# A change to a kernel

A Trainium2 kernel in raw Bass. Each change is traced through the code before it is run; then its result is given, and at the end why.

## The inputs

From the reference program:

~~~python
kernel_name = 'mk_flamingo_gated_d1_seqx_r4_92a3e9'
~~~

The reference program's inputs, by name, type and shape:

~~~text
x: float32 [16, 128, 1024]
ctx_4096: float32 [16, 128, 1024]
g_xattn: float32 [1]
g_ffn: float32 [1]
L0_xattn_Wq: float32 [128, 128]
L0_xattn_bq: float32 [128]
L0_xattn_Wk: float32 [128, 128]
L0_xattn_bk: float32 [128]
L0_xattn_Wv: float32 [128, 128]
L0_xattn_bv: float32 [128]
L0_xattn_Wo: float32 [128, 128]
L0_xattn_bo: float32 [128]
L0_ffn_gate_w: int32 [1024, 3584]
L0_ffn_gate_z: int32 [8, 3584]
L0_ffn_gate_s: float32 [8, 3584]
L0_ffn_up_w: int32 [1024, 3584]
L0_ffn_up_z: int32 [8, 3584]
L0_ffn_up_s: float32 [8, 3584]
L0_ffn_down_w: int32 [3584, 1024]
L0_ffn_down_z: int32 [28, 1024]
L0_ffn_down_s: float32 [28, 1024]
~~~

## The kernel

This version passes the check below. Parts that the changes do not touch are left out, as marked.

~~~python
import concourse.bass as bass
from concourse import mybir
from contextlib import ExitStack
def flamingo_layer(nc, x_in, ctx_in, g_xattn, g_ffn, WqT, bq, WkT, bk, WvT, bv, WoT, bo,
                   gate_w, gate_z, gate_s, up_w, up_z, up_s, down_w, down_z, down_s, out):
    fp32, fp16, bf16, i32 = mybir.dt.float32, mybir.dt.float16, mybir.dt.bfloat16, mybir.dt.int32
    ALU, ACT, AX = mybir.AluOpType, mybir.ActivationFunctionType, mybir.AxisListType
    P = 128
    B, C, T = x_in.shape
    HEADS, WIN = 8, 16
    HD = C // HEADS
    PAD = WIN // 2
    QB = 32
    KW = QB + WIN
    NJ = T // QB
    HG = 4
    GC = HG * HD
    S = 4
    JQ = NJ // S
    JJ = P // QB
    JG = JQ // JJ
    HALF = 512
    EPS = 1e-5
    MASKED = -1e30
    VW = P // QB
    NV = T // P
    F = gate_w.shape[1]
    NK = T // P
    SC = 2
    NC = F // (P * SC)
    ROWS = B * C
    TB = 1024
    NT = ROWS // TB
    TT = TB // P
    NQT = NT * SC
    QU = 3 * NK
    NU = NQT * QU
    QG = 2 * NK
    QS = QG - 2
    NCT = T // P
    LAG = NK + 3
    FIRST_LATE = NQT * NK - LAG
    LATE_DVE = (FIRST_LATE + 2, FIRST_LATE + 5, FIRST_LATE + 9, FIRST_LATE + 10)
    D_DVE = (2, 7)
    XS = 256.0
    KH = NK // 2
    NGU = 4 * SC
    ND = 2 * SC
    NPC = NGU + ND
    ctx = ExitStack()
    with ctx:
        def sb(name, shape, dt, stack=ctx):
            return stack.enter_context(nc.sbuf_tensor(name, shape, dt))
        def sem(name):
            return ctx.enter_context(nc.semaphore(name))
        xT = sb("xT", [P, B, 2, NK, P], fp16)
        ident = sb("ident", [P, P], fp32)
        gates = sb("gates", [P, 2], fp32)
        tanh_g = sb("tanh_g", [P, 2], fp32)
        scales = sb("scales", [P, F // P, 3, NK], fp32)
        scale = sb("scale", [P, 2, SC, 3, NK], fp32)
        def as_rows(b, n=1):
            return xT[:, b:b + n].rearrange("p b h k r -> p (b h k r)").bitcast(fp32)
        def columns(n):
            return as_rows(TT, TT).rearrange("p (b t) -> p b t", b=TT)[:, :, n * P:(n + 1) * P]
# ... lines 66 to 92 left out
        rows.append(sb("row3", [P, T], fp32, att))
# ... lines 94 to 96 left out
        on = as_rows(B - 1).rearrange("p (n c) -> p n c", c=C)
# ... lines 98 to 109 left out
        v_pad = xr[:, C:2 * C].bitcast(fp16).rearrange("p (h a d) -> p h a d", a=2, d=HD)
        V_MOVES = 16 * 2 * (VW + 2)
        def halves_of_p(buf):
            at = p_hl[:, buf, 0:2 * JQ * 2 * KW].rearrange("p (x h k) -> p x h k", h=2, k=KW)
            return at[:, :, 0, :], at[:, :, 1, :]
        def slot_of(j):
            return j % VW * NV + j // VW
        def sums_at(n):
            at = JQ * KW + JG * HEADS * (n % 2)
            return bank[4][:, 0:JG * HEADS] if n == S * B - 1 else score[0][:, at:at + JG * HEADS]
        att.close()
        raw_w = sb("raw_w", [P, 2, KH, P], i32)
        raw_z = sb("raw_z", [P, 2, KH, P], i32)
        w_int = sb("w_int", [P, 2, SC, 2, NK, P], fp16)
        d_int = sb("d_int", [P, 2, SC, T], fp16)
        acc = sb("acc", [P, 2, 2, TB], fp32)
        h_hi = sb("h_hi", [P, 2, TB], fp16)
        h_lo = sb("h_lo", [P, 2, TB], fp16)
        d_part = sb("d_part", [P, 2, TB], fp32)
        oacc = sb("oacc", [P, NCT, NT, TB], fp32)
        row_dram = nc.dram_tensor("rows_after_attention", (B, P, T), fp32, kind="Internal").ap()
        pair = [ctx.enter_context(nc.psum_tensor(f"bank{n}", [P, 2, HALF], fp32)) for n in range(4)]
        bank = [pair[n // 2][:, n % 2, :] for n in range(8)]
        proj, score, mixed = (bank[0], bank[1], bank[7]), bank[2:4], bank[6]
        turned = [half[:, :].bitcast(fp16) for half in bank[4:6]]
        all_scores = pair[1][:, :, 0:JQ * KW].rearrange("p n (j k) -> p n j k", k=KW)
        all_mixed = mixed[:, 0:JG * HEADS * 2 * HD].rearrange("p (x a d) -> p x a d", a=2, d=HD)
        wv_loaded, wk_loaded, wq_loaded, wo_loaded = (
            sem("wv_loaded"), sem("wk_loaded"), sem("wq_loaded"), sem("wo_loaded"))
        bias_loaded, bv_loaded, gates_loaded = sem("bias_loaded"), sem("bv_loaded"), sem("gates_loaded")
        zeroed, consts_made, masks_made, gates_ready = (
            sem("zeroed"), sem("consts_made"), sem("masks_made"), sem("gates_ready"))
        km_zeroed = [sem("km0_zeroed"), sem("km1_zeroed")]
        bias_turned, bias_summed, bias_ready = sem("bias_turned"), sem("bias_summed"), sem("bias_ready")
        pad_hi, pad_lo, pad_placed = sem("pad_hi"), sem("pad_lo"), sem("pad_placed")
        x_loaded = [sem("even_x_loaded"), sem("odd_x_loaded")]
        ctx_loaded, k_moved, v_placed, row_kept = sem("ctx_loaded"), sem("k_moved"), sem("v_placed"), sem("row_kept")
        eps_added, root_taken = [sem("eps_added"), sem("eps2_added")], [sem("root_taken"), sem("root2_taken")]
        stats_done, mv_done, shift_done, x_normed = (
            sem("stats_done"), sem("mv_done"), sem("shift_done"), sem("x_normed"))
        stats2_done, mv2_done, shift2_done, row_normed = (
            sem("stats2_done"), sem("mv2_done"), sem("shift2_done"), sem("row_normed"))
        residual_set = sem("residual_set")
        projected, high_taken, emptied_proj = sem("projected"), sem("high_taken"), sem("emptied_proj")
        scores_ready, max_ready, shifted, probs_ready, p_hi, p_lo = (
            sem("scores_ready"), sem("max_ready"), sem("shifted"), sem("probs_ready"), sem("p_hi"), sem("p_lo"))
        probs_turned, pT_ready, mix_ready = sem("probs_turned"), sem("pT_ready"), sem("mix_ready")
        sums_ready, sums_inverted, mix_taken, normalized, turned_back = (
            sem("sums_ready"), sem("sums_inverted"), sem("mix_taken"), sem("normalized"), sem("turned_back"))
        s_loaded, s_turned, s_kept = sem("s_loaded"), sem("s_turned"), sem("s_kept")
        raw_loaded = [sem("raw0_loaded"), sem("raw1_loaded")]
        zero_taken, w_cast, scale_ready = sem("zero_taken"), sem("w_cast"), sem("scale_ready")
        unit_ready, acc_started, summed, silu_ready, hid_ready, h_hi_ready, h_lo_ready = (
            sem("unit_ready"), sem("acc_started"), sem("summed"), sem("silu_ready"), sem("hid_ready"),
            sem("h_hi_ready"), sem("h_lo_ready"))
        down_ready, d_summed, d_scaled, d_added = (
            sem("down_ready"), sem("d_summed"), sem("d_scaled"), sem("d_added"))
        row_back = [sem(f"rows_of_block{t}_back") for t in range(NT)]
        out_turned, out_ready = sem("out_turned"), sem("out_ready")
        stored, oacc_zeroed = sem("stored"), sem("oacc_zeroed")
        def tasks_of(b, s):
            v, k, q = ([(kind, b + 1, n) for n in range(2)] if b + 1 < B else [] for kind in "vkq")
            t, o = ([(kind, b - 1, n) for n in range(2)] if b else [] for kind in "to")
            x = [("x", b - 2, 0)] if b >= 2 else []
            x_end = [("x", b - 3, 1)] if b >= 3 else []
            return ((x_end, k[:1], k[1:]), (q[:1], q[1:], t[:1]), (v[:1], v[1:], t[1:]), (x, o[:1], o[1:]))[s]
        first_tasks = [(kind, 0, n) for kind in "kqv" for n in range(2)]
        end_tasks = [("x", B - 3, 1), ("t", B - 1, 0)]
        last_tasks = [("t", B - 1, 1)] + [(kind, b, n) for kind, b in (("x", B - 2), ("o", B - 1), ("x", B - 1))
                                          for n in range(2)]
        tasks = first_tasks + [t for b in range(B) for s in range(S) for part in tasks_of(b, s) for t in part]
        tasks += end_tasks
        n_ring = len(tasks)
        tasks += last_tasks
        place = {t: n for n, t in enumerate(tasks)}
        low_place = {t: n for n, t in enumerate([t for t in tasks if t[0] != "t"])}
        high_place = {t: n for n, t in enumerate([t for t in tasks if t[0] not in "ot"])}
        def done(kind, b, n):
            return place[kind, b, n] + 1
        def high_done(kind, b, n):
            return high_place[kind, b, n] + 1
        def low_done(kind, b, n):
            return low_place[kind, b, n] + 1
        def bank_emptied(kind, b, n):
            return (turned_back, 2 * b + n + 1) if kind == "t" else (emptied_proj, low_done(kind, b, n))
        LAST_MIX, LAST_T, LAST_X, LAST_O, LAST_TURN = 2, 5, 8, 11, 20
        NEXT_NORM, LAST_ADD, LAST_STD, LAST_NORM, LAST_XT = 4, 12, 13, 16, 21
# ... lines 197 to 200 left out
        def bank_of(kind, b, n):
            if (kind, b, n) in last_pair:
                return pair[last_pair[kind, b, n]][:, n, :]
            return proj[place[kind, b, n] % len(proj)]
        ZERO_SUMS_AT, EARLY_TILES = (1, 4, 7, 12, 25, 29, 31, 34), 6
        N_CAST, FIRST_EVERY = 4, 5
        def quarter(u):
            q = u // QU
            return q, q // SC, q % SC, u % QU // 3, u % 3
        def down_unit(c, u):
            x = u // 3 - LAG
            return None if isinstance(c, int) and NQT * NK * c + x < 0 else x
        def count(c, x, mine):
            own = [r for r in range(NK) if by_dve(r) == mine]
            late = [r for r in range(FIRST_LATE, x + 1) if (r in LATE_DVE) == mine] if c == NC - 1 else []
            x = min(x, FIRST_LATE - 1) if c == NC - 1 else x
            return (c * NQT + x // NK) * len(own) + sum(r <= x % NK for r in own) + len(late)
        def by_dve(x):
            return (x + LAG) % NK in D_DVE
        def taken_by_dve(c, x):
            return x in LATE_DVE if c == NC - 1 and x >= FIRST_LATE else by_dve(x)
        def ahead(c, x):
            if x < 0:
                c, x = c - 1, x + NQT * NK
            return (c, x - NK) if x // NK % SC else (c - 1, x + NK)
        def down_emptied(c, x):
            return (d_summed if by_dve(x) else d_scaled), count(c, x, by_dve(x))
        def emptied(c, u):
            before = u - 4
            while True:
                cc, v = (c - 1, before + NU) if before < 0 else (c, before)
                if isinstance(cc, int) and cc < 0:
                    return None
                q, t, i, k, m = quarter(v)
                if m < 2 and k == 0:
                    return acc_started, (cc * NQT + q) * 2 + m + 1
                if m < 2:
                    return summed, (cc * NQT + q) * QS + 2 * k + m - 1
                if down_unit(cc, v) is not None:
                    return down_emptied(cc, down_unit(cc, v))
                before -= 4
        def due(c, u, late, last):
            every = FIRST_EVERY if c == 0 else 8
            j, at = (u - late) // every, (u - late) % every
            if c == 0:
                n = N_CAST + j
                return [] if u < late or at or n >= NPC + NGU else [(n // NPC, n % NPC)]
            if u < late or at or j >= NPC:
                return []
            if j < ND:
                return [(c, NGU + j)]
            return [] if last else [(c + 1, j - ND)]
# ... lines 253 to 261 left out
        def end_emptied(n):
            if n < 4:
                return emptied(NC - 1, NU + n)
            kind, x = end[n - 4]
            if kind != "down":
                return out_ready, outs.index((kind, x)) + 1
            return (d_summed if x in LATE_DVE else d_scaled), count(NC - 1, x, x in LATE_DVE)
        def passes(one):
            for c in range(NC):
                one(c, c % 2, c == 0, c == NC - 1)
        block = ctx.enter_context(nc.Block())
        @block.sync
        def _(sp):
            def load_x(b):
                if b >= 4:
                    sp.wait_ge(row_kept, 16 * (b - 3))
                    sp.wait_ge(row_normed, b - 3)
                if b >= 2:
                    sp.wait_ge(x_normed, b - 1)
                sp.dma_start(rows[b % 4][:, :], x_in[b]).then_inc(x_loaded[b % 2], 16)
            def load_ctx(b):
                if b:
                    sp.wait_ge(projected, done("k", b - 1, 1))
                    sp.wait_ge(projected, done("v", b - 1, 1))
                sp.dma_start(ct[:, :], ctx_in[b]).then_inc(ctx_loaded, 16)
            def move_k(b):
                sp.wait_ge(emptied_proj, low_done("k", b, 1))
                if b < 2:
                    sp.wait_ge(km_zeroed[b % 2], 1)
                else:
                    sp.wait_ge(scores_ready, S * (b - 1))
                for h in range(HG):
                    for hg in range(2):
                        lo = GC * hg + HD * h
                        sp.dma_start(km[b % 2][lo:lo + HD, :, h, PAD:PAD + T], k_hl[lo:lo + HD, :, :]).then_inc(k_moved, 16)
# ... lines 297 to 311 left out
            def place_pads():
                sp.wait_ge(pad_lo, 1)
                for par in range(2):
                    for d in (0, KW):
                        sp.dma_start(vt[par][d:d + PAD, slot_of(0)], v_pad[0:PAD]).then_inc(pad_placed, 16)
                        sp.dma_start(vt[par][d + KW - PAD:d + KW, slot_of(NJ - 1)], v_pad[0:PAD]).then_inc(pad_placed, 16)
            def keep_row(b):
                sp.wait_ge(emptied_proj, low_done("o", b, 1))
                sp.dma_start(row_dram[b], rows[b % 4][:, :]).then_inc(row_kept, 16)
# ... lines 321 to 331 left out
            place_pads()
            def load_piece(c, n, first=False):
                slot = n % 2
                if not first:
# ... lines 336 to 348 left out
            def first_weights(pieces):
                for n in pieces:
                    if n == 0:
                        sp.wait_ge(projected, done("v", B - 1, 1))
                        sp.wait_ge(k_moved, 128 * B)
                        sp.wait_ge(v_placed, V_MOVES * B)
                        sp.wait_ge(row_kept, 16 * (B - 3))
                        sp.wait_ge(scores_ready, S * (B - 1))
                    load_piece(0, n, n < 2)
# ... lines 358 to 373 left out
            def one(c, par, first, last):
                for n in range(NGU, NPC):
                    load_piece(c, n)
                    if first and n == NGU + 1:
                        keep_row(B - 1)
                if not last:
                    for n in range(NGU):
                        load_piece(c + 1, n)
            passes(one)
            for b in range(B):
                if b % TT == 0:
                    sp.wait_ge(unit_ready, (NC * NQT - (NT - 1 - b // TT) * SC) * QG)
                sp.dma_start(as_rows(b), row_dram[b]).then_inc(row_back[b // TT], 16)
            for n, (kind, x) in enumerate(outs):
# ... lines 388 to 395 left out
        def _(pool):
            nc.gpsimd.memset(minus_half[:, :], -0.5).then_inc(consts_made, 1)
            nc.gpsimd.memset(ident[:, :], 0.0).then_inc(consts_made, 1)
            nc.gpsimd.memset(spread[:, :], 0.0).then_inc(consts_made, 1)
            nc.gpsimd.memset(window[:, :], 0.0).then_inc(consts_made, 1)
            nc.gpsimd.memset(ones16[:, :], 1.0).then_inc(zeroed, 1)
            for buf in range(2):
                nc.gpsimd.memset(p_hl[:, buf, 2 * JQ * 2 * KW:], 0.0).then_inc(zeroed, 1)
            def inverse_std(b, which, moments_ready, used, made):
                pool.wait_ge(moments_ready, b + 1)
                if b:
                    pool.wait_ge(used, b)
                one = slice(which, which + 1)
                nc.gpsimd.tensor_scalar(var_eps[:, one], mv[:, which, 1:2], EPS, None, ALU.add)\
                    .then_inc(eps_added[which], 1)
                pool.wait_ge(eps_added[which], b + 1)
                nc.gpsimd.tensor_tensor(rstd[:, one], var_eps[:, one], minus_half[:, :], ALU.pow)\
                    .then_inc(root_taken[which], 1)
                pool.wait_ge(root_taken[which], b + 1)
                nc.gpsimd.tensor_scalar(shift[:, one], mv[:, which, 0:1], rstd[:, one], -1.0, ALU.mult, ALU.mult)\
                    .then_inc(made, 1)
            def set_residual(b):
                if b == 0:
                    pool.wait_ge(bias_ready, 1)
                pool.wait_ge(x_normed, b + 1)
                nc.gpsimd.tensor_scalar(rows[b % 4][:, :], rows[b % 4][:, :], bo_g[:, 0:1], None, ALU.add)\
                    .then_inc(residual_set, 1)
            def split_p(b, s):
                n, buf = S * b + s, (S * b + s) % 2
                pool.wait_ge(probs_ready, n + 1)
                if n >= 2:
                    pool.wait_ge(probs_turned, n - 1)
                src = pr[:, buf].rearrange("p g x k -> p (g x) k")
                hi, lo = halves_of_p(buf)
                nc.gpsimd.tensor_copy(hi, src).then_inc(p_hi, 1)
                pool.wait_ge(p_hi, n + 1)
                nc.gpsimd.tensor_tensor(lo, src, hi, ALU.subtract).then_inc(p_lo, 1)
            def normalize(n):
                b, s = n // S, n % S
                pool.wait_ge(mix_taken, n + 1)
                pool.wait_ge(sums_inverted, n + 1)
                if b:
                    pool.wait_ge(projected, done("t", b - 1, s // 2))
                nc.gpsimd.tensor_tensor(on[:, JG * s:JG * (s + 1), :].rearrange("p g (h d) -> p (g h) d", d=HD),
                                        o_sum[:, n % 2], rinv[:, n % 2].unsqueeze(2).to_broadcast([P, JG * HEADS, HD]),
                                        ALU.mult).then_inc(normalized, 1)
            def take_zero(c, n):
                slot = n % 2
                pool.wait_ge(raw_loaded[slot], (c * (NPC // 2) + n // 2 + 1) * 32)
                nc.gpsimd.tensor_tensor(raw_z[:, slot], raw_w[:, slot], raw_z[:, slot], ALU.subtract)\
                    .then_inc(zero_taken, 1)
            pool.wait_ge(consts_made, 4)
            nc.gpsimd.affine_select(out=ident[:, :], in_=ident[:, :], compare_op=ALU.not_equal, fill=1.0,
                                    base=0, pattern=[[-1, P]], channel_multiplier=1).then_inc(masks_made, 1)
            for jj in range(JJ):
                if jj:
                    pool.wait_ge(masks_made, 1 + jj)
                at = spread[0:QB, QB * jj:QB * jj + QB]
                nc.gpsimd.affine_select(out=at, in_=at, compare_op=ALU.not_equal, fill=1.0, base=0,
                                        pattern=[[-1, QB]], channel_multiplier=1).then_inc(masks_made, 1)
            win = window[0:QB, :]
            nc.gpsimd.affine_select(out=win, in_=win, compare_op=ALU.is_ge, fill=MASKED, base=0,
                                    pattern=[[1, KW]], channel_multiplier=-1).then_inc(masks_made, 1)
            pool.wait_ge(masks_made, 2 + JJ)
            nc.gpsimd.affine_select(out=win, in_=win, compare_op=ALU.is_ge, fill=MASKED, base=WIN - 1,
                                    pattern=[[-1, KW]], channel_multiplier=1).then_inc(masks_made, 1)
            pool.wait_ge(masks_made, 3 + JJ)
            inverse_std(0, 0, mv_done, x_normed, shift_done)
            nc.gpsimd.tensor_copy(ident16[:, :], ident[:, :]).then_inc(masks_made, 1)
            inverse_std(1, 0, mv_done, x_normed, shift_done)
            nc.gpsimd.memset(km[1][:, :, :, :].rearrange("p a h t -> p (a h t)").bitcast(fp32), 0.0)\
                .then_inc(km_zeroed[1], 1)
            for b in range(B):
# ... lines 469 to 474 left out
                        set_residual(b)
                    split_p(b, s)
                    if b == B - 1:
                        take_zero(0, s)
                    if s == 3 and b + 2 < B:
                        inverse_std(b + 2, 0, mv_done, x_normed, shift_done)
            normalize(S * B - 3)
            normalize(S * B - 2)
            inverse_std(B - 2, 1, mv2_done, row_normed, shift2_done)
            normalize(S * B - 1)
            def low_hidden(c, q):
                c, q = (c - 1, NQT - 1) if q < 0 else (c, q)
                pool.wait_ge(h_hi_ready, c * NQT + q + 1)
                nc.gpsimd.tensor_tensor(h_lo[:, q % 2, :], acc[:, q % 2, 0, :], h_hi[:, q % 2, :], ALU.subtract)\
                    .then_inc(h_lo_ready, 1)
            def add_down(c, x):
                n = count(c, x, False)
                pool.wait_ge(d_scaled, n)
                if n > 1:
                    pool.wait_ge(d_added, n - 1)
                else:
                    pool.wait_ge(oacc_zeroed, NCT)
                cc, xx = ahead(c, x)
                if cc >= 0 and taken_by_dve(cc, xx):
                    pool.wait_ge(d_summed, count(cc, xx, True))
                part = d_part[:, (count(c, x, False) - 1) % 2, :]
                into = oacc[:, x % NCT, x // NCT // SC % NT, :]
                nc.gpsimd.tensor_tensor(into, into, part, ALU.add).then_inc(d_added, 1)
            def zero_sums(tile):
                if tile == 0:
                    pool.wait_ge(unit_ready, 1)
                if tile == 1:
                    pool.wait_ge(unit_ready, 3)
                if tile == EARLY_TILES:
                    pool.wait_ge(row_kept, 16 * B)
                    pool.wait_ge(emptied_proj, len(low_place))
                nc.gpsimd.memset(oacc[:, tile], 0.0).then_inc(oacc_zeroed, 1)
            def one(c, par, first, last):
                for u in range(NU):
                    for at in due(c, u, 0, last):
                        take_zero(*at)
                    if first and u in ZERO_SUMS_AT:
                        zero_sums(ZERO_SUMS_AT.index(u))
                    if first and u == LAST_STD:
                        inverse_std(B - 1, 1, mv2_done, row_normed, shift2_done)
                    if u % QU == 4 and not (first and u == 4):
                        low_hidden(c, u // QU - 1)
                    x = down_unit(c, u)
                    if u % 3 == 2 and x is not None and not by_dve(x):
                        add_down(c, x)
            passes(one)
            low_hidden(NC, -1)
            for kind, x in end:
                if kind == "down" and x not in LATE_DVE:
                    add_down(NC - 1, x)
        @block.scalar
        def _(act):
            def take_high(kind, b, n):
# ... lines 533 to 536 left out
                if kind == "t":
                    nc.scalar.activation(oT[:, n * HALF:(n + 1) * HALF], src, ACT.Copy).then_inc(turned_back, 1)
                elif kind == "v":
                    if n == 0 and b:
                        act.wait_ge(v_placed, V_MOVES * b)
                    nc.scalar.activation(vn_hl[:, 4 * n:4 * n + 4, :, 0, :],
                                         src.rearrange("p (n h d) -> p n h d", h=HEADS, d=HD), ACT.Copy)\
                        .then_inc(high_taken, 1)
                elif kind == "k":
                    if n == 0 and b:
                        act.wait_ge(k_moved, 128 * b)
                    nc.scalar.activation(k_hl[:, 0, n * HALF:(n + 1) * HALF], src, ACT.Identity, bias=bias[:, 1:2])\
                        .then_inc(high_taken, 1)
                elif kind == "q":
                    nc.scalar.activation(q_hl[b % 2][:, 0, n * HALF:(n + 1) * HALF], src, ACT.Identity, bias=bias[:, 0:1])\
                        .then_inc(high_taken, 1)
# ... lines 553 to 555 left out
            def exp(n):
                act.wait_ge(shifted, n + 1)
                nc.scalar.activation(pr[:, n % 2], pr[:, n % 2], ACT.Exp, scale=HD ** -0.5).then_inc(probs_ready, 1)
            def take_pT(n):
                act.wait_ge(probs_turned, n + 1)
                for hg in range(2):
                    last = nc.scalar.activation(pT[0:2 * KW, n % 2, hg, :], turned[hg][0:2 * KW, :], ACT.Copy)
                last.then_inc(pT_ready, 1)
            def norm_x(b):
                act.wait_ge(shift_done, b + 1)
                if b:
                    act.wait_ge(projected, done("o", b - 3, 1) if b >= 3 else done("q", b - 1, 1))
                nc.scalar.activation(xn[:, :], rows[b % 4][:, :], ACT.Identity, bias=shift[:, 0:1], scale=rstd[:, 0:1])\
                    .then_inc(x_normed, 1)
            def norm_row(b):
                act.wait_ge(shift2_done, b + 1)
                if b:
                    act.wait_ge(projected, done("x", b - 1, 1))
                else:
                    act.wait_ge(pad_placed, 128)
                nc.scalar.activation(xr[:, :], rows[b % 4][:, :], ACT.Identity, bias=shift[:, 1:2], scale=rstd[:, 1:2])\
                    .then_inc(row_normed, 1)
            def cast_piece(c, n, par):
# ... lines 579 to 584 left out
                else:
                    if not isinstance(c, int) or c >= 2:
                        act.wait_ge(down_ready, (c - 1) * NQT * NCT + 1)
                    col = n % 2 * HALF
                    dst = d_int[:, par, (n - NGU) // 2, col:col + HALF]
# ... lines 590 to 639 left out
            def take_scales(c, par):
                if not isinstance(c, int) or c >= 2:
                    act.wait_ge(summed, (c - 1) * NQT * QS)
                    act.wait_ge(d_summed, count(c - 1, -1, True))
                nc.scalar.activation(scale[:, par], scales[:, bass.ds(c * SC, SC)], ACT.Copy).then_inc(scale_ready, 1)
            def start(c, u, par):
                q, t, i, k, m = quarter(u)
                act.wait_ge(unit_ready, (c * NQT + q) * QG + m + 1)
                if u == 0:
                    act.wait_ge(scale_ready, c + 1)
                if m == 0 and (not isinstance(c, int) or c > 0 or q >= 2):
                    act.wait_ge(h_lo_ready, c * NQT + q - 1)
                nc.scalar.activation(acc[:, q % 2, m, :], pair[u % 4][:, :, :].rearrange("p h r -> p (h r)"),
                                     ACT.Copy, scale=scale[:, par, i, m, 0:1]).then_inc(acc_started, 1)
            def silu(c, q):
                act.wait_ge(summed, (c * NQT + q + 1) * QS - 1)
                nc.scalar.activation(acc[:, q % 2, 0, :], acc[:, q % 2, 0, :], ACT.Silu, scale=1.0 / XS)\
                    .then_inc(silu_ready, 1)
            def high_hidden(c, q):
                c, q = (c - 1, NQT - 1) if q < 0 else (c, q)
                act.wait_ge(hid_ready, c * NQT + q + 1)
                if not isinstance(c, int) or c > 0 or q >= 2:
                    act.wait_ge(down_ready, (c * NQT + q - 1) * NCT)
                nc.scalar.activation(h_hi[:, q % 2, :], acc[:, q % 2, 0, :], ACT.Copy).then_inc(h_hi_ready, 1)
            def scale_down(c, x, par, slot):
                n = count(c, x, False)
                act.wait_ge(down_ready, c * NQT * NCT + x + 1)
                if not isinstance(n, int) or n > 2:
                    act.wait_ge(d_added, n - 2)
                nc.scalar.activation(d_part[:, (count(c, x, False) - 1) % 2, :],
                                     pair[slot][:, :, :].rearrange("p h r -> p (h r)"), ACT.Copy,
                                     scale=scale[:, par, x // NCT % SC, 2, x % NCT:x % NCT + 1])\
                    .then_inc(d_scaled, 1)
            act.wait_ge(s_kept, 2)
            cast_piece(0, N_CAST - 1, 0)
            take_scales(0, 0)
            def one(c, par, first, last):
                for u in range(NU):
                    if u % QU < 2:
                        start(c, u, par)
                    if first and u == NEXT_NORM:
                        norm_row(B - 2)
                    if first and u == LAST_NORM:
                        norm_row(B - 1)
                    if first and u - 1 in last_at:
                        for t in last_at[u - 1]:
                            take_high(*t)
                    if u % QU == 3 and not (first and u == 3):
                        high_hidden(c, u // QU - 1)
                    if u % QU == QU - 2:
                        silu(c, u // QU)
                    x = down_unit(c, u)
                    if u % 3 == 2 and x is not None and not by_dve(x):
                        scale_down(c, x, par if x >= 0 else 1 - par, u % 4)
                    for cc, n in due(c, u, 3 if first else 5, last):
                        cast_piece(cc, n, cc % 2)
                    if u == NU - 3 and not last:
                        take_scales(c + 1, 1 - par)
            passes(one)
            high_hidden(NC, -1)
            for n, (kind, x) in enumerate(end):
                if kind == "down" and x not in LATE_DVE:
                    scale_down(NC - 1, x, 1, n % 4)
        @block.vector
        def _(dve):
            def moments(b, which, s_stats, s_mv):
                for n in range(2):
                    nc.vector.bn_stats(out=stats[:, which, n, :], in_=rows[b % 4][:, n * HALF:(n + 1) * HALF])\
                        .then_inc(s_stats, 1)
                dve.wait_ge(s_stats, 2 * b + 2)
                nc.vector.bn_aggr(out=mv[:, which, :], in_=stats[:, which, :, :]).then_inc(s_mv, 1)
            def moments_x(b):
                dve.wait_ge(x_loaded[b % 2], 16 * (b // 2 + 1))
                if b:
                    dve.wait_ge(shift_done, b)
                moments(b, 0, stats_done, mv_done)
            def moments_row(b):
                dve.wait_ge(emptied_proj, low_done("o", b, 1))
                if b:
                    dve.wait_ge(shift2_done, b)
                moments(b, 1, stats2_done, mv2_done)
            def soften(b, s):
                n, buf = S * b + s, (S * b + s) % 2
                dve.wait_ge(scores_ready, n + 1)
                nc.vector.tensor_reduce(rmax[:, buf], all_scores, AX.X, ALU.max).then_inc(max_ready, 1)
                if n >= 3:
                    invert_sums(n - 3)
                dve.wait_ge(max_ready, n + 1)
                if n >= 2:
                    dve.wait_ge(p_lo, n - 1)
                nc.vector.tensor_tensor(pr[:, buf], all_scores,
                                        rmax[:, buf].unsqueeze(3).to_broadcast([P, 2, JQ, KW]),
                                        ALU.subtract).then_inc(shifted, 1)
            def invert_sums(n):
                dve.wait_ge(sums_ready, n + 1)
                if n >= 2:
                    dve.wait_ge(normalized, n - 1)
                nc.vector.reciprocal(rinv[:, n % 2], sums_at(n)).then_inc(sums_inverted, 1)
            def take_mix(n):
                dve.wait_ge(mix_ready, n + 1)
                if n >= 2:
                    dve.wait_ge(normalized, n - 1)
                nc.vector.tensor_reduce(o_sum[:, n % 2], all_mixed.rearrange("p x a d -> p x d a"), AX.X, ALU.add)\
                    .then_inc(mix_taken, 1)
            def take_low(kind, b, n):
                src = bank_of(kind, b, n)
                if kind == "o":
                    dve.wait_ge(projected, done(kind, b, n))
                    if n == 0:
                        dve.wait_ge(residual_set, b + 1)
                    row = rows[b % 4][:, n * HALF:(n + 1) * HALF]
                    nc.vector.scalar_tensor_tensor(out=row, in0=src, scalar=tanh_g[:, 0:1], in1=row,
                                                   op0=ALU.mult, op1=ALU.add).then_inc(emptied_proj, 1)
                    return
                if kind == "t":
                    return
                dve.wait_ge(high_taken, high_done(kind, b, n))
                if kind == "v":
                    hi, lo = (vn_hl[:, 4 * n:4 * n + 4, :, part, :] for part in range(2))
                    nc.vector.tensor_tensor(lo, src.rearrange("p (n h d) -> p n h d", h=HEADS, d=HD), hi,
                                            ALU.subtract).then_inc(emptied_proj, 1)
                elif kind == "k":
                    hi, lo = (k_hl[:, part, n * HALF:(n + 1) * HALF] for part in range(2))
                    nc.vector.scalar_tensor_tensor(out=lo, in0=src, scalar=bias[:, 1:2], in1=hi,
                                                   op0=ALU.add, op1=ALU.subtract).then_inc(emptied_proj, 1)
                elif kind == "q":
                    hi, lo = (q_hl[b % 2][:, part, n * HALF:(n + 1) * HALF] for part in range(2))
                    nc.vector.scalar_tensor_tensor(out=lo, in0=src, scalar=bias[:, 0:1], in1=hi,
                                                   op0=ALU.add, op1=ALU.subtract).then_inc(emptied_proj, 1)
                elif kind == "x":
                    hi, lo = (xT[:, b, part, 4 * n:4 * n + 4, :].rearrange("p k r -> p (k r)") for part in range(2))
# ... lines 771 to 776 left out
            for t in first_tasks:
                take_low(*t)
            dve.wait_ge(pad_hi, 1)
            nc.vector.scalar_tensor_tensor(out=v_pad[:, :, 1, :], in0=bv_all.rearrange("p (h d) -> p h d", d=HD),
                                           scalar=-1.0, in1=v_pad[:, :, 0, :],
                                           op0=ALU.mult, op1=ALU.subtract).then_inc(pad_lo, 1)
            dve.wait_ge(gates_ready, 1)
            for b in range(B):
                for s in range(S):
# ... lines 786 to 796 left out
                    if s == 3 and b + 2 < B:
                        moments_x(b + 2)
            dve.wait_ge(sums_ready, S * B - 1)
            invert_sums(S * B - 3)
            invert_sums(S * B - 2)
# ... lines 802 to 807 left out
            def add_unit(c, u, par):
                q, t, i, k, m = quarter(u)
                n = (c * NQT + q) * QS + 2 * k + m - 2
                dve.wait_ge(unit_ready, (c * NQT + q) * QG + 2 * k + m + 1)
                if k == 1:
                    dve.wait_ge(acc_started, (c * NQT + q) * 2 + m + 1)
                else:
                    dve.wait_ge(summed, n - 1)
                into = acc[:, q % 2, m, :]
                nc.vector.scalar_tensor_tensor(
                    out=into, in0=pair[u % 4][:, :, :].rearrange("p h r -> p (h r)"),
                    scalar=scale[:, par, i, m, k:k + 1], in1=into, op0=ALU.mult, op1=ALU.add).then_inc(summed, 1)
            def hidden(c, q):
                dve.wait_ge(silu_ready, c * NQT + q + 1)
                dve.wait_ge(summed, (c * NQT + q + 1) * QS)
                nc.vector.scalar_tensor_tensor(out=acc[:, q % 2, 0, :], in0=acc[:, q % 2, 1, :], scalar=1.0 / XS,
                                               in1=acc[:, q % 2, 0, :], op0=ALU.mult, op1=ALU.mult)\
                    .then_inc(hid_ready, 1)
            def add_down(c, x, par, slot):
                n = count(c, x, True)
                dve.wait_ge(down_ready, c * NQT * NCT + x + 1)
                if n > 1:
                    dve.wait_ge(d_summed, n - 1)
                else:
                    dve.wait_ge(oacc_zeroed, NCT)
                cc, xx = ahead(c, x)
                if cc >= 0 and not taken_by_dve(cc, xx):
                    dve.wait_ge(d_added, count(cc, xx, False))
                into = oacc[:, x % NCT, x // NCT // SC % NT, :]
                src = pair[slot][:, :, :].rearrange("p h r -> p (h r)")
                by = scale[:, par, x // NCT % SC, 2, x % NCT:x % NCT + 1]
                nc.vector.scalar_tensor_tensor(out=into, in0=src, scalar=by, in1=into,
                                               op0=ALU.mult, op1=ALU.add).then_inc(d_summed, 1)
            def finish(kind, x, slot):
                m = outs.index((kind, x))
                dve.wait_ge(out_turned, m + 1)
                if x == 0:
                    dve.wait_ge(row_back[kind == "col"], 16 * TT)
                src = pair[slot][:, :, :].rearrange("p h r -> p (h r)")
                if kind == "out":
                    to = as_rows(x)
                else:
                    to, src = columns(x), src.rearrange("p (b t) -> p b t", b=TT)
                nc.vector.scalar_tensor_tensor(out=to, in0=src, scalar=tanh_g[:, 1:2], in1=to,
                                               op0=ALU.mult, op1=ALU.add).then_inc(out_ready, 1)
            def one(c, par, first, last):
                for u in range(NU):
# ... lines 855 to 861 left out
                    x = down_unit(c, u)
                    if u % 3 == 2 and x is not None and by_dve(x):
                        add_down(c, x, par if x >= 0 else 1 - par, u % 4)
                    if u % QU == QU - 1:
                        hidden(c, u // QU)
            passes(one)
            for n, (kind, x) in enumerate(end):
                if kind != "down":
                    finish(kind, x, n % 4)
                elif x in LATE_DVE:
                    add_down(NC - 1, x, 1, n % 4)
        @block.tensor
        def _(pe):
            def project(kind, b, n):
                to = bank_of(kind, b, n)
                if (kind, b, n) not in last_pair and place[kind, b, n] >= len(proj):
                    pe.wait_ge(*bank_emptied(*tasks[place[kind, b, n] - len(proj)]))
                half = slice(n * HALF, (n + 1) * HALF)
# ... lines 880 to 925 left out
            def turn_probs(n):
                pe.wait_ge(p_lo, n + 1)
                if n:
                    pe.wait_ge(pT_ready, n)
                for hg in range(2):
                    for x in range(JQ):
                        at = (hg * JQ + x) * 2 * KW
                        last = nc.tensor.transpose(turned[hg][:, x * P:(x + 1) * P], p_hl[:, n % 2, at:at + P], ident16[:, :])
                last.then_inc(probs_turned, 1)
            def add_up(n):
                pe.wait_ge(pT_ready, n + 1)
                for jg in range(JG):
                    for h in range(HEADS):
                        x = jg * HEADS + h
                        at = (jg * HG + h % HG) * P
                        last = nc.tensor.matmul(sums_at(n)[:, x:x + 1], pT[0:2 * KW, n % 2, h // HG, at:at + P],
                                                ones16[0:2 * KW, :], start=True, stop=True, skip_group_check=True)
                last.then_inc(sums_ready, 1)
# ... lines 944 to 975 left out
            pe.wait_ge(wo_loaded, 32)
            nc.tensor.matmul(mixed[:, 0:1], wo[:, :], bv_col[:, :], start=True, stop=True).then_inc(bias_turned, 1)
            pe.wait_ge(s_loaded, 48)
            for n in range(F // P):
# ... lines 980 to 1011 left out
            def integer_product(dst, weights, rows_of):
                for h in range(2):
                    for part in range(2):
                        last = nc.tensor.matmul(dst[:, h, :], weights, rows_of(h, part),
                                                start=(part == 0), stop=(part == 1))
                return last
            def gate_up(c, u, par):
                q, t, i, k, m = quarter(u)
                if t == 0 and k in (0, KH):
                    pe.wait_ge(w_cast, c * NPC + 4 * i + (1 + m if k == 0 else 3 + m))
                half = TT // 2
                integer_product(pair[u % 4], w_int[:, par, i, m, k, :],
                                lambda h, part: xT[:, t * TT + h * half:t * TT + (h + 1) * half, part, k, :])\
                    .then_inc(unit_ready, 1)
            def down(c, x, par, slot):
                q, i = x // NCT, x // NCT % SC
                if x % NCT == 0:
                    pe.wait_ge(h_lo_ready, c * NQT + q + 1)
                    if q // SC % NT == 0:
                        pe.wait_ge(w_cast, c * NPC + NGU + 2 * i + 2)
                col = x % NCT * P
                integer_product(pair[slot], d_int[:, par, i, col:col + P],
                                lambda h, part: (h_hi, h_lo)[part][:, q % 2, h * HALF:(h + 1) * HALF])\
                    .then_inc(down_ready, 1)
            def turn_out(b, slot):
                if b == 0:
                    x = SC * NCT - 1
                    pe.wait_ge(d_summed, count(NC - 1, x, True))
                    pe.wait_ge(d_added, count(NC - 1, x, False))
                r = b * P
                for ct_ in range(NCT):
                    last = nc.tensor.transpose(pair[slot][:, ct_ // 4, ct_ % 4 * P:(ct_ % 4 + 1) * P],
                                               oacc[:, ct_, 0, r:r + P], ident[:, :])
                last.then_inc(out_turned, 1)
            def turn_col(ct_, slot):
                x = NQT * NCT - NCT + ct_
                pe.wait_ge(d_summed if x in LATE_DVE else d_added, count(NC - 1, x, x in LATE_DVE))
                for b in range(TT):
                    last = nc.tensor.transpose(pair[slot][:, b // 4, b % 4 * P:(b % 4 + 1) * P],
                                               oacc[:, ct_, 1, b * P:(b + 1) * P], ident[:, :])
                last.then_inc(out_turned, 1)
            def one(c, par, first, last):
                for u in range(NU):
                    x = down_unit(c, u)
                    if first and u in last_at:
                        if emptied(c, u):
                            pe.wait_ge(*emptied(c, u))
                        for t in last_at[u]:
                            project(*t)
                    if first and u == LAST_MIX:
                        mix(S * B - 1)
                        add_up(S * B - 1)
                    if u % 3 == 2 and x is None:
                        continue
                    if first and u - 4 in last_at:
# ... lines 1067 to 1084 left out
            for n, (kind, x) in enumerate(end):
                pe.wait_ge(*end_emptied(n))
                if kind == "down":
                    down(NC - 1, x, 1, n % 4)
                elif kind == "out":
                    turn_out(x, n % 4)
                else:
                    turn_col(x, n % 4)
_INS = ['x', 'ctx_4096', 'g_xattn', 'g_ffn', 'L0_xattn_Wq', 'L0_xattn_bq', 'L0_xattn_Wk', 'L0_xattn_bk',
# ... lines 1094 to 1096 left out
_TRANSPOSED = ('L0_xattn_Wq', 'L0_xattn_Wk', 'L0_xattn_Wv', 'L0_xattn_Wo')
def kernel(**inputs):
# ... lines 1099 to 1104 left out
    for name in _INS:
# ... lines 1106 to 1108 left out
        args.append(nc.dram_tensor(f"in_{name}_dram", a.shape, _mybir.dt.from_np(a.dtype), kind="ExternalInput").ap())
    args.append(nc.dram_tensor("out_0_dram", (16, 128, 1024), _mybir.dt.float32, kind="ExternalOutput").ap())
# ... lines 1111 to 1114 left out
~~~

## The check

Each version is built for the chip and then run in the instruction-level simulator with its race detector on. The run must end, and the outputs must be finite and agree with the reference within bounds. A version can fail by a data race, a semaphore race, a deadlock, NaN or inf, wrong values, a read of memory that it has not written, or a refusal by the build. The simulator fills memory that was never written with NaN and refuses most reads of bytes that still belong to an earlier tile.

## Change 1, to the kernel above

~~~diff
--- before.py
+++ after.py
@@ -39,6 +39,7 @@
     QS = QG - 2
     NCT = T // P
     LAG = NK + 3
+    NPART = 4
     FIRST_LATE = NQT * NK - LAG
     LATE_DVE = (FIRST_LATE + 2, FIRST_LATE + 5, FIRST_LATE + 9, FIRST_LATE + 10)
     D_DVE = (2, 7)
@@ -125,7 +126,7 @@
         acc = sb("acc", [P, 2, 2, TB], fp32)
         h_hi = sb("h_hi", [P, 2, TB], fp16)
         h_lo = sb("h_lo", [P, 2, TB], fp16)
-        d_part = sb("d_part", [P, 2, TB], fp32)
+        d_part = sb("d_part", [P, NPART, TB], fp32)
         oacc = sb("oacc", [P, NCT, NT, TB], fp32)
         row_dram = nc.dram_tensor("rows_after_attention", (B, P, T), fp32, kind="Internal").ap()
         pair = [ctx.enter_context(nc.psum_tensor(f"bank{n}", [P, 2, HALF], fp32)) for n in range(4)]
@@ -162,8 +163,8 @@
         unit_ready, acc_started, summed, silu_ready, hid_ready, h_hi_ready, h_lo_ready = (
             sem("unit_ready"), sem("acc_started"), sem("summed"), sem("silu_ready"), sem("hid_ready"),
             sem("h_hi_ready"), sem("h_lo_ready"))
-        down_ready, d_summed, d_scaled, d_added = (
-            sem("down_ready"), sem("d_summed"), sem("d_scaled"), sem("d_added"))
+        down_ready, d_summed, d_scaled = sem("down_ready"), sem("d_summed"), sem("d_scaled")
+        d_added = [sem(f"d_added{n}") for n in range(NPART)]
         row_back = [sem(f"rows_of_block{t}_back") for t in range(NT)]
         out_turned, out_ready = sem("out_turned"), sem("out_ready")
         stored, oacc_zeroed = sem("stored"), sem("oacc_zeroed")
@@ -217,6 +218,8 @@
             return (c * NQT + x // NK) * len(own) + sum(r <= x % NK for r in own) + len(late)
         def by_dve(x):
             return (x + LAG) % NK in D_DVE
+        def d_landed(n):
+            return d_added[(n - 1) % NPART], 16 * ((n - 1) // NPART + 1)
         def taken_by_dve(c, x):
             return x in LATE_DVE if c == NC - 1 and x >= FIRST_LATE else by_dve(x)
         def ahead(c, x):
@@ -490,16 +493,16 @@
             def add_down(c, x):
                 n = count(c, x, False)
                 pool.wait_ge(d_scaled, n)
-                if n > 1:
-                    pool.wait_ge(d_added, n - 1)
-                else:
+                if n == 1:
                     pool.wait_ge(oacc_zeroed, NCT)
                 cc, xx = ahead(c, x)
                 if cc >= 0 and taken_by_dve(cc, xx):
                     pool.wait_ge(d_summed, count(cc, xx, True))
-                part = d_part[:, (count(c, x, False) - 1) % 2, :]
+                elif cc >= 0:
+                    pool.wait_ge(*d_landed(count(cc, xx, False)))
+                part = d_part[:, (n - 1) % NPART, :]
                 into = oacc[:, x % NCT, x // NCT // SC % NT, :]
-                nc.gpsimd.tensor_tensor(into, into, part, ALU.add).then_inc(d_added, 1)
+                nc.gpsimd.dma_start(into, part, accum_op=ALU.add).then_inc(d_landed(n)[0], 16)
             def zero_sums(tile):
                 if tile == 0:
                     pool.wait_ge(unit_ready, 1)
@@ -664,9 +667,9 @@
             def scale_down(c, x, par, slot):
                 n = count(c, x, False)
                 act.wait_ge(down_ready, c * NQT * NCT + x + 1)
-                if not isinstance(n, int) or n > 2:
-                    act.wait_ge(d_added, n - 2)
-                nc.scalar.activation(d_part[:, (count(c, x, False) - 1) % 2, :],
+                if n > NPART:
+                    act.wait_ge(*d_landed(n - NPART))
+                nc.scalar.activation(d_part[:, (n - 1) % NPART, :],
                                      pair[slot][:, :, :].rearrange("p h r -> p (h r)"), ACT.Copy,
                                      scale=scale[:, par, x // NCT % SC, 2, x % NCT:x % NCT + 1])\
                     .then_inc(d_scaled, 1)
@@ -832,7 +835,7 @@
                     dve.wait_ge(oacc_zeroed, NCT)
                 cc, xx = ahead(c, x)
                 if cc >= 0 and not taken_by_dve(cc, xx):
-                    dve.wait_ge(d_added, count(cc, xx, False))
+                    dve.wait_ge(*d_landed(count(cc, xx, False)))
                 into = oacc[:, x % NCT, x // NCT // SC % NT, :]
                 src = pair[slot][:, :, :].rearrange("p h r -> p (h r)")
                 by = scale[:, par, x // NCT % SC, 2, x % NCT:x % NCT + 1]
@@ -1037,7 +1040,8 @@
                 if b == 0:
                     x = SC * NCT - 1
                     pe.wait_ge(d_summed, count(NC - 1, x, True))
-                    pe.wait_ge(d_added, count(NC - 1, x, False))
+                    for n in range(NPART):
+                        pe.wait_ge(*d_landed(count(NC - 1, x, False) - n))
                 r = b * P
                 for ct_ in range(NCT):
                     last = nc.tensor.transpose(pair[slot][:, ct_ // 4, ct_ % 4 * P:(ct_ % 4 + 1) * P],
@@ -1045,7 +1049,10 @@
                 last.then_inc(out_turned, 1)
             def turn_col(ct_, slot):
                 x = NQT * NCT - NCT + ct_
-                pe.wait_ge(d_summed if x in LATE_DVE else d_added, count(NC - 1, x, x in LATE_DVE))
+                if x in LATE_DVE:
+                    pe.wait_ge(d_summed, count(NC - 1, x, True))
+                else:
+                    pe.wait_ge(*d_landed(count(NC - 1, x, False)))
                 for b in range(TT):
                     last = nc.tensor.transpose(pair[slot][:, b // 4, b % 4 * P:(b % 4 + 1) * P],
                                                oacc[:, ct_, 1, b * P:(b + 1) * P], ident[:, :])
~~~

### Trace

1. Hunks in order.
   - `NPART = 4` is a new constant.
   - `d_part` goes from `[P, 2, TB]` to `[P, NPART, TB]` fp32. It is allocated before `oacc` in the region freed by `att.close()`.
   - `d_added` becomes four semaphores, and `d_landed(n)` is new.
   - Pool `add_down` replaces a `tensor_tensor` by an accumulating `dma_start` and drops the wait on the previous add. It gains a wait when the add before it on the same bytes was Pool's.
   - `scale_down` gets slot `(n - 1) % NPART` and a wait on `n - NPART`.
   - DVE `add_down`, `turn_out` and `turn_col` wait through `d_landed`.

2. Numbers. T = 1024, B = 16 and C = 128 follow from the output and input shapes. So NK = 8, NT = 2, TT = 8, NQT = 4, QU = 24, NU = 96, NCT = 8, LAG = 11, FIRST_LATE = 21 and LATE_DVE = (23, 26, 30, 31). `by_dve(x)` holds for x%8 in {4, 7}. Apart from the last pass from FIRST_LATE on, Pool takes the other six of each eight.

3. Is the new operand legal? Both sides are fp32 SBUF, `[P, 1024]`, with partitions in dim 0. The Trainium skill's DMA page ties accumulate during DMA to the GpSimd software path, and this DMA is issued there with no cast. That closes.

4. Can two DMAs on one semaphore confuse a wait?
   - n=1 uses `d_added[0]` to 16, n=2 uses `[1]`, n=4 uses `[3]`, and n=5 uses `[0]` to 32.
   - DMA 5 is issued after `pool.wait_ge(d_scaled, 5)`. The fifth `scale_down` waited for `d_landed(1)`, so DMA 1 had landed in full.
   - The same holds for every n and n-4. Each semaphore has one DMA in flight, so an intermediate count cannot be filled by a later one.

5. Is a `d_part` slot overwritten while it is read? ACT writes slot `(n-1)%4` only after `d_landed(n - NPART)`, the last reader of that slot. The DMA reads after `d_scaled` reaches n. Closed.

6. Are read-modify-writes of one `oacc` block ordered? The skill warns that nothing holds the bytes during an accumulating DMA.
   - First trips: x=0 has `ahead(0,0)` = (-1, 8), so no earlier add exists. n==1 waits `oacc_zeroed` for all 8 tiles, and later Pool instructions issue behind that wait.
   - x=8 has ahead (0,0): Pool waits `d_landed(1)`.
   - x=4 and x=12 are DVE's, ordered by `d_summed`.
   - Middle: c=1, x=0 has ahead (0,8). The Pool wait is `count(0,8,False)` = 7, so `d_added[2]` >= 32.
   - Last pass: x=23 has ahead (c-1,31), DVE's. x=26 has ahead (c,18), so DVE waits `d_landed`. x=28 has ahead (c,20), so Pool waits `d_summed`. x=29 has ahead (c,21), both Pool, through `elif cc >= 0`.
   - Blocks in flight together are different blocks. Closed.

7. Do the final readers wait for enough?
   - `turn_out` reads t=0, x up to 15. It waits for the last four Pool adds, and each older one landed before its slot successor (step 4).
   - `turn_col` reads x=24..31: 26, 30 and 31 by `d_summed`, the rest by `d_landed`. The partial at x-8 was waited for by the final adder. Closed.
   - No wait names work that depends on itself: ACT for n needs DMA n-4, and Pool for n needs ACT n. No cycle appears.

8. Space, in bytes per partition after the change.
   - `xT` 65536, `ident` 512, gates 16, `scale` 384.
   - `raw_w` and `raw_z` 8192, `w_int` 16384, `d_int` 8192, `acc` 16384, `h_hi` and `h_lo` 8192, `d_part` 16384, `oacc` 65536. These come to 205712.
   - `scales` adds F/128*96, which is 2688 with F = 3584, making 208400.
   - The skill gives about 208 KiB, 212992, as usable. About 4,500 remain, less any small permanent tensor in the lines left out. A refusal is not shown, though it is near.

9. What did the growth move? Offsets are counted from the start of the freed region.
   - Before: `d_part` 57344-65536 and `oacc` from 65536. After: `d_part` 57344-73728 and `oacc` from 73728.
   - One `oacc` tile is NT*TB*4 = 8192 bytes, exactly the growth. New tile k covers the bytes of old tile k+1.
   - The region is shared with attention tensors on the `att` stack, such as `row3`. They remain in use in pass 0: `norm_row(B - 2)` at u=4, `norm_row(B - 1)` at u=16 and `keep_row(B - 1)` on the sync queue.

10. Do the guards of `zero_sums` follow the move? They are unchanged and keyed by tile index. Tile 0 waits `unit_ready` 1, tile 1 waits 3, and tile `EARLY_TILES` = 6 waits `row_kept` 16*B and `emptied_proj` for all tasks.
    - Old tile 6's bytes, 114688-122880, now belong to tile 5. It is cleared at u=29, before tile 6's waits at u=31.
    - Old tile 1's bytes now belong to tile 0, cleared at u=1 behind only `unit_ready` 1. For the last mix, `normalize(S * B - 1)` already implies `mix_taken` and `sums_inverted`, so that mix is not exposed. Other readers are in lines left out.

11. Does something else order tile 5's memset at u=29 behind the row store?
    - Pool passed `take_zero(0, 9)` at u=25, which needs piece 9 loaded. `keep_row(B - 1)` is issued after that load, when `n == NGU + 1`.
    - `low_hidden(0, 0)` at u=28 waits `h_hi_ready`. ACT signals that after `norm_row(B - 1)`, so ACT's read of the row is covered.
    - The DMA `sp.dma_start(row_dram[b], rows[b % 4][:, :])` signals only `row_kept`. Pool waits for it only at tile 6, so nothing orders that read before the tile 5 memset.

12. Do rows lie there? The exact `att` layout is in lines left out. The former boundary of six early tiles, with `row_kept` for every row required from the seventh, points to a live row in old tile 6. `row3`, the row of b=15, is appended late on that stack. Its bytes would now fall in tile 5, or partly in it.

13. Weighing. The DMA protocol itself closes at every place tested. The exposed part is the 8192-byte move of `oacc` under zeroing guards left at the old indices. The likely failure is the Pool memset of tile 5 against the unfinished row store, an unordered pair for the race detector. It could also disturb row 15. Space is the second risk. The forecast is a data race, held back by the unseen layout.

Verdict before the run: it fails with a data race (chance of passing: 27 in 100).

### Result

The version failed with a data race.

~~~text
RaceCondition: Single-core race (core 0)
WRITE(oacc) without proper synchronization with prior op READ(row3) that updates row_kept to 256, but this WRITE only waited on row_kept >= 240. The prior op is SDMA packets on HWDGE queue of SP (qSPDynamicHW) engines 0,1,2,3,4,5,6,7,8,9,10,11,12,13,14,15 (#401 on engine 0).
Prior Instruction I-613 :  SP DMACopy wait:S[emptied_proj]>=158 out=[dt.float32@rows_after_attention_set+1966080:[[1024, 128], [1, 1024]]] in=[dt.float32@row3_set:[[1024, 128], [1, 1024]]] queue=qSPDynamicHW mode=Copy oob_is_err=True cce_op=AluOpType.bypass single_packet=False ant_dge_precooked=True  update:S[row_kept]+=16
Current Instruction I-2031 :  PL Memset out=[dt.float32@oacc_set+10240:[[16384, 128], [1, 2048]]] mode=Const constant=0  update:S[oacc_zeroed]++1
Prior Instruction Traceback:
  File
~~~

## Trying a fix

Steps 9 to 11 found it: `oacc_set+10240` at 2048 elements per tile is tile 5, cleared with `row_kept` known only to 240 while the `row3` store makes it 256. Restoring `oacc`'s old offset mends every shifted tile; the two added slots then need their own guard.

~~~diff
--- before.py
+++ after.py
@@ -127,6 +127,7 @@
         h_hi = sb("h_hi", [P, 2, TB], fp16)
         h_lo = sb("h_lo", [P, 2, TB], fp16)
-        d_part = sb("d_part", [P, NPART, TB], fp32)
+        d_part = sb("d_part", [P, 2, TB], fp32)
         oacc = sb("oacc", [P, NCT, NT, TB], fp32)
+        d_more = sb("d_more", [P, NPART - 2, TB], fp32)
         row_dram = nc.dram_tensor("rows_after_attention", (B, P, T), fp32, kind="Internal").ap()
         pair = [ctx.enter_context(nc.psum_tensor(f"bank{n}", [P, 2, HALF], fp32)) for n in range(4)]
@@ -221,4 +222,7 @@
         def d_landed(n):
             return d_added[(n - 1) % NPART], 16 * ((n - 1) // NPART + 1)
+        def part_of(n):
+            at = (n - 1) % NPART
+            return d_part[:, at, :] if at < 2 else d_more[:, at - 2, :]
         def taken_by_dve(c, x):
             return x in LATE_DVE if c == NC - 1 and x >= FIRST_LATE else by_dve(x)
@@ -501,5 +505,5 @@
                 elif cc >= 0:
                     pool.wait_ge(*d_landed(count(cc, xx, False)))
-                part = d_part[:, (n - 1) % NPART, :]
+                part = part_of(n)
                 into = oacc[:, x % NCT, x // NCT // SC % NT, :]
                 nc.gpsimd.dma_start(into, part, accum_op=ALU.add).then_inc(d_landed(n)[0], 16)
@@ -670,5 +674,7 @@
                 if n > NPART:
                     act.wait_ge(*d_landed(n - NPART))
-                nc.scalar.activation(d_part[:, (n - 1) % NPART, :],
+                if n == 3:
+                    act.wait_ge(oacc_zeroed, NCT)
+                nc.scalar.activation(part_of(n),
                                      pair[slot][:, :, :].rearrange("p h r -> p (h r)"), ACT.Copy,
                                      scale=scale[:, par, x // NCT % SC, 2, x % NCT:x % NCT + 1])\
~~~

`oacc` returns to offset 65536, so the unchanged guards fit all eight tiles. `d_more` takes 131072 to 139264; its first write, at u=41, waits for the eighth memset at u=34, which follows `row_kept` 256 and the last `emptied_proj`. Pool needs nothing from ACT at u=41 before then, so no cycle appears. The space total is the failing version's, which built. The remaining risk is a fault in the accumulating DMAs that the race hid. Chance of passing: 82 in 100.

The patched version passed the check.

The run confirms that `oacc` at its old place ends the race and that the four-slot accumulating DMAs pass; the patched version was not run on a chip. The patch cures the fault and keeps the change whole. What lay under `d_more`, and whether its first write needs the `n == 3` wait on `oacc_zeroed`, rests on left-out lines, so the "own guard" is a precaution.

## Why change 1 failed

A wait that protects reused bytes must come before the first write to those bytes, whatever tile index the code attaches to it. The rule comes from the `tile == EARLY_TILES` guard and from the order that the message reports missing. In the passing kernel the bytes of the row that tile 5 clears after the change belonged to tile 6, behind the full wait.

On a chip (not run) the hazard is real: the Trainium skill's architecture page says engines run in parallel and unsynced access is a hazard. If the memset caught the store, zeros would enter row 15; timing decides how often.

The trace in hindsight. Steps 9 to 12 decided it and hold. Step 12 inferred the position of `row3` from the six-tile boundary, because the `att` layout is in left-out lines; the message confirms the overlap. Step 10 left other readers of old tile 1's bytes open. Step 8's doubt is settled: the failing version was built and reached the race detector, so space did not refuse it. The patched version keeps the same accumulating DMAs and `d_landed` waits, which supports steps 4 to 7.

To carry over. When a change moves a buffer within a region reused from tensors still live, as when one ahead of it grows, recompute which old bytes each tile covers, and check that the waits for those tensors still precede the first write to them.
